# A change to a kernel

A Trainium2 kernel in raw Bass for eight cores. Each change is traced through the code before it is run; then its result is given, and at the end why.

## The inputs

From the reference program:

~~~python
kernel_name = 'mk_macaron_d2_jaxref_r8_d034b1'
~~~

The reference program's inputs, by name, type and shape, before any split over the cores:

~~~text
L0_attn_x: float32 [8, 256, 128]
L0_attn_Wqkv: float32 [384, 128]
L0_attn_Wproj: float32 [128, 128]
L0_attn_bproj: float32 [128]
L0_ffn_norm_g: float32 [128]
L0_ffn_norm_b: float32 [128]
L0_ffn_slot_g: float32 [128]
L0_ffn_slot_b: float32 [128]
L0_ffn_scale: float32 [1]
L0_ffn_slot_embeds: float32 [16, 64, 128]
L0_ffn_Wg: float32 [16, 128, 256]
L0_ffn_bg: float32 [16, 256]
L0_ffn_Wu: float32 [16, 128, 256]
L0_ffn_bu: float32 [16, 256]
L0_ffn_Wd: float32 [16, 256, 128]
L0_ffn_bd: float32 [16, 128]
L1_attn_Wq: float32 [128, 128]
L1_attn_Wk: float32 [128, 128]
L1_attn_Wv: float32 [128, 128]
L1_attn_Wo: float32 [128, 128]
L1_attn_bo: float32 [128]
L1_attn_proj: float32 [16, 32, 8]
L1_ffn_w1_w: float32 [512, 128]
L1_ffn_w1_s: float32 [512]
L1_ffn_w2_w: float32 [512, 128]
L1_ffn_w2_s: float32 [512]
L1_ffn_h1_w: float32 [512, 512]
L1_ffn_h1_s: float32 [512]
L1_ffn_h2_w: float32 [512, 512]
L1_ffn_h2_s: float32 [512]
L1_ffn_w3_w: float32 [128, 512]
L1_ffn_w3_s: float32 [128]
~~~

## The kernel

This version passes the check below. Parts that the changes do not touch are left out, as marked.

~~~python
from contextlib import ExitStack
import concourse.bass as bass
import concourse.mybir as mybir
import numpy as np
ALU = mybir.AluOpType
ACT = mybir.ActivationFunctionType
F32 = mybir.dt.float32
F32R = mybir.dt.float32r
BF16 = mybir.dt.bfloat16
I32 = mybir.dt.int32
AX_X = mybir.AxisListType.X
AX_XY = mybir.AxisListType.XY
P = 128
CORES, SEQ, D = 8, 256, 128
PER = SEQ // P
EXPERTS, SLOTS, FE = 16, 64, 256
NSLOT = EXPERTS * SLOTS
ST = NSLOT // P
BANKS_L = ST // 2
EW = 3 * FE
W_BIAS, W_DOWN, PAIR = 2 * EW, 2 * EW + 2 * FE, 2 * EW + 2 * FE + D
HEADS, HD = 16, 8
FEAT = 32
HF = HEADS * FEAT
FG = HF // P
HG = HEADS // FG
QK_BANKS = ((0, 6), (1, 3))
NORM_BANK = (3, 2, 3, 3)
PHI_BANK = ((0, 1), (4, 5))
VA = HG * HD + HG
HID = 512
HK = HID // P
W12, H1 = 2 * HID, 2 * HID + HK * HID
H2 = H1 + HK * HID
FFW = H2 + HK * D
LOW = H2 // ST
LN_EPS = 1e-5
ATT_EPS = 1e-6
QK_SCALE = HD ** -0.5
MIXTURE_TILES = 13056
SLOT_BANK = (2, 3)
DISP_BANK = (4, 5, 6, 4)
SUM_BANK = (7, 5, 7, 5)
ROWS_BY = ("PPAA", "VVAA")
TOKENS = PER * D
CHECKS = (2, 3, 5, 6)
LEAD = 4
WARM = {"start": 18, "slots": 2, "m0": 10, "la_features": 2, "la_kv": 2, "la_sums": 3, "la": 0, "m1": 10, "f0": 4, "fa_sums": 3, "fa": 8}
STAGES = ("m0", "la", "m1", "f0", "fa", "f1")
BEFORE = dict(zip(STAGES, ("ld",) + STAGES[:-1]))
LN_TOTALS = dict(moments=2 * PER, var=PER, rstd=PER, z=PER, zturned=PER)
MOE_TOTALS = dict(
    LN_TOTALS, zt0=1, zt1=1, affine=1, z_full=1, logits=BANKS_L, max_s=BANKS_L, exp=ST, rz=1, disp_turned=BANKS_L,
    disp_a=BANKS_L // 2, disp_b=BANKS_L // 2, slots=BANKS_L, slots_t=BANKS_L, max_part=PER, max_turned=1, negmax_n=1, shifted=BANKS_L,
    comb=BANKS_L, gate_up=ST, biased=ST, gelu=ST, hmid=ST, hturned=ST, hmid_t=ST, down=ST, eout=ST, combined=PER, zcol=PER)
FFN_TOTALS = dict(
    LN_TOTALS, zhi=PER, zlo=PER, gate=HK, up=HK, silu=HK, mixed=HK, hidden0=HK, hidden1=HK, whole1=HK, whole2=HK, last=PER,
    **{f"{part}{layer}": HK for part in ("hi", "lo") for layer in range(2)})
TOTALS = {"m1": MOE_TOTALS, "f1": FFN_TOTALS}
EARLY = {}
LATE = {}
def columns(table, parts):
    at = 0
    for name, width in parts:
        table[name] = slice(at, at + width)
        at += width
    return at
N_EARLY = columns(EARLY, (("ident", P), ("norm_g", 1), ("norm_b", 1), ("slot_g", 1), ("slot_b", 1), ("scale", 1)))
N_LATE = columns(LATE, (("wqkv", 3 * D), ("wproj", D), ("headmask", D), ("bproj", D), ("bo", D), ("fw", 4 * D),
                        ("wqk_rows", 2 * D), ("proj_bd", HF), ("featmask", VA), ("ffn_s", 4 * HK), ("w3_s", D), ("headcols", HEADS)))
def as32(ap):
    return ap.bitcast(F32)
def build(nc, ins, out):
    with ExitStack() as ctx:
        def sb(name, shape, dtype=F32, scope=ctx):
            return scope.enter_context(nc.sbuf_tensor(name, shape, dtype))
        sems = {}
        def sem(name):
            stage, _, what = name.partition("_")
            if stage in ("m0", "m1", "f0", "f1") and what != "x":
                name = f"{stage[0]}_{what}"
            if name not in sems:
                sems[name] = ctx.enter_context(nc.semaphore(name))
            return sems[name]
        def earlier(name):
            stage, _, what = name.partition("_")
            return TOTALS[stage][what] if stage in TOTALS and what != "x" else 0
        def reached(name, value):
            return sem(name), value + earlier(name)
        class Steps:
            def __init__(self, name):
                self.sem, self.n = sem(name), earlier(name)
            def step(self):
                self.n += 1
                return self.sem, 1
        first = sb("first", [P, TOKENS + N_EARLY])
        x = first[:, 0:TOKENS].rearrange("p (i d) -> p i d", i=PER)
# ... lines 98 to 111 left out
        qk_feat = sb("qk_feat", [P, 2, HF])
        ffw = sb("ffw", [P, FFW])
        ffw_hi = sb("ffw_hi", [P, H2], F32R)
        differs = sb("differs", [P, LOW])
        inexact_sum = sb("inexact_sum", [P, ST])
# ... lines 117 to 125 left out
        z_gained = sb("z_gained", [P, PER, D], F32, moe)
        gate_up = sb("gate_up", [P, LEAD, 2 * FE], F32, moe)
        disp_t = sb("disp_t", [P, ST, SEQ], F32, moe)
        disp = sb("disp", [P, BANKS_L, PER, 2 * P], F32, moe)
# ... lines 130 to 135 left out
        slots_t = sb("slots_t", [P, NSLOT], F32, moe)
        gate = sb("gate", [P, 2, FE], F32, moe)
        hmid = sb("hmid", [P, 2, FE], F32, moe)
        hmid_t = sb("hmid_t", [P, 2, FE], F32, moe)
# ... lines 140 to 164 left out
        fa_o = sb("fa_o", [P, PER, D], F32, fav)
        fa_ot = sb("fa_ot", [P, SEQ], F32, fav)
        fav.close()
        beyond = ExitStack()
        sb("mixture_tiles", [P, MIXTURE_TILES], F32, beyond)
        experts = ExitStack()
        wx = sb("wx", [P, ST, PAIR], F32, experts)
        experts.close()
        ffn = ExitStack()
        fz_hi = sb("fz_hi", [P, SEQ], F32R, ffn)
        fz_lo = sb("fz_lo", [P, SEQ], F32R, ffn)
        silu_out = sb("silu_out", [P, HK, SEQ], F32, ffn)
        act_whole = sb("act_whole", [P, 3, HK, SEQ], F32, ffn)
        act_hi = sb("act_hi", [P, 2, HK, SEQ], F32R, ffn)
        act_lo = sb("act_lo", [P, 2, HK, SEQ], F32R, ffn)
        ffn.close()
        beyond.close()
        ps = ctx.enter_context(nc.psum_tensor("ps", [P, 8, 512], F32))
        block = ctx.enter_context(nc.Block())
        def half(i):
            return slice(i * P, i * P + P)
        def lt(name):
            return late[:, LATE[name]]
        def early_col(name):
            return early[:, EARLY[name]]
        slot_rows = disp[:].rearrange("p k i n -> p (k i n)")[:, 0:NSLOT].rearrange("p (t d) -> p t d", t=ST)
        SH = ST // 2
        def rows_of(h, engine):
            return [h * SH + j for j in range(SH) if ROWS_BY[h][j] == engine]
        @block.sync
        def _(sp):
            for h in range(2):
                sp.dma_start(slot_rows[:, h * SH:h * SH + SH, :].rearrange("p t d -> p (t d)"), ins["slot_embeds"][h])\
                    .then_inc(sem(f"ld_slots{h}"), 16)
            for t in range(ST):
                sp.dma_start(wx[:, t, :], ins["wx"][t]).then_inc(sem(f"ld_pair{t}"), 16)
            sp.dma_start(late[:], ins["late"]).then_inc(sem("ld_late"), 16)
            sp.dma_start(ffw[:], ins["ffw"]).then_inc(sem("ld_ffw"), 16)
            view = out.rearrange("(t p) d -> p t d", p=P)
            sp.wait_ge(sem("f1_x"), 1)
            sp.dma_start(view[:, 0, :], x[:, 0, :]).then_inc(sem("stored"), 16)
            sp.wait_ge(sem("stored"), 16 * PER)
        @block.gpsimd
        def _(pool):
            def reciprocal_deviation(st):
                for i in range(PER):
                    pool.wait_ge(*reached(f"{st}_var", i + 1))
                    pool.tensor_tensor(rstd[st][:, i:i + 1], var[st][:, i:i + 1], half_power[:, 0:1], ALU.pow).then_inc(sem(f"{st}_rstd"), 1)
            def affine_rows(st):
                gain, bias = (norm_rows[:, k * D:k * D + D].unsqueeze(1).broadcast_to([P, PER, D]) for k in range(2))
                if st == "m0":
                    pool.wait_ge(sem("ld_rows"), 16)
                pool.wait_ge(*reached(f"{st}_z", PER))
                pool.tensor_tensor(z_gained[:], z[st][:], gain, ALU.mult).then_inc(sem(f"{st}_affine"), 1)
                pool.wait_ge(*reached(f"{st}_affine", 1))
                pool.tensor_tensor(z_full[:], z_gained[:], bias, ALU.add).then_inc(sem(f"{st}_z_full"), 1)
            def with_bias(st, k, name):
                pool.wait_ge(sem(f"{BEFORE[st]}_x"), PER)
                if k == 0:
                    pool.wait_ge(sem("ld_late"), 16)
                pool.tensor_tensor(x_bias[:, k], x[:], lt(name).unsqueeze(1).broadcast_to([P, PER, D]), ALU.add)\
                    .then_inc(sem(f"{st}_xbias"), 1)
            pool.memset(half_power[:], -0.5).then_inc(sem("pool_const"), 1)
            pool.wait_ge(sem("pool_const"), 1)
            def slot_deviation(h):
                pool.wait_ge(sem("slot_var"), h + 1)
                cut = slice(h * SH, h * SH + SH)
                pool.tensor_tensor(slot_r[:, 1, cut], slot_r[:, 0, cut], half_power[:, 0:SH], ALU.pow).then_inc(sem("slot_rstd"), 1)
            def slot_norms(h):
                pool.wait_ge(sem("slot_shift"), h + 1)
                for t in rows_of(h, "P"):
                    pool.tensor_scalar(slot_rows[:, t, :], slot_rows[:, t, :], slot_r[:, 1, t:t + 1], slot_stat[:, t, 0:1], ALU.mult, ALU.add)\
                        .then_inc(sem(f"slot_normP{h}"), 1)
            slot_deviation(0)
# ... lines 239 to 243 left out
            pool.wait_ge(sem("ld_late"), 16)
            pool.dma_start(ffw_hi[:], ins["ffw"][:, 0:H2]).then_inc(sem("ffw_hi"), 16)
            reciprocal_deviation("la")
            with_bias("la", 0, "bproj")
            pool.wait_ge(sem("w3_half"), 1)
            w3 = ffw[:, H2:].rearrange("p (k d) -> p k d", k=HK)
            pool.wait_ge(sem("ld_ffw"), 16)
            pool.tensor_tensor(w3, w3, w3_half[:].unsqueeze(1).broadcast_to([P, HK, D]), ALU.mult).then_inc(sem("w3_scaled"), 1)
# ... lines 252 to 258 left out
        def _(pe):
            def turn(dst, src):
                return pe.transpose(dst, src, ident)
            def keep_clock(bank, n):
                for _ in range(n):
                    pe.matmul(ps[:, bank, :], zeros[:, 0:P], zeros[:], start=True, stop=True, skip_group_check=True)
            def turn_tokens(st, banks):
                for i in range(PER):
                    pe.wait_ge(*reached(f"{st}_z", i + 1))
                    turn(ps[:, banks[i], 0:P], z[st][:, i, :])\
                        .then_inc(sem(f"{st}_zturned"), 1)
            def turn_slot_rows(h):
                for j in range(SH):
                    who = ROWS_BY[h][j]
                    pe.wait_ge(sem(f"slot_norm{who}{h}"), ROWS_BY[h][:j + 1].count(who))
                    mm = turn(ps[:, SLOT_BANK[h], half(j)], slot_rows[:, h * SH + j, :])
                mm.then_inc(sem("slot_turned"), 1)
            def moe_tensor(st):
# ... lines 277 to 299 left out
                def dispatch_ready(k):
                    pe.wait_ge(*reached(f"{st}_disp_b" if k < 2 else f"{st}_disp_a", k % 2 + 1))
                def turn_dispatch(k):
                    pe.wait_ge(*reached(f"{st}_exp", 2 * k + 2))
                    if k == 3:
                        dispatch_ready(0)
                    for i in range(PER):
                        for h in range(2):
                            mm = turn(ps[:, DISP_BANK[k], i * SEQ + h * P:i * SEQ + h * P + P], disp_t[:, 2 * k + h, half(i)])
                    mm.then_inc(sem(f"{st}_disp_turned"), 1)
                def slots(k):
                    dispatch_ready(k)
                    if k == 0:
                        pe.wait_ge(*reached(f"{st}_z_full", 1))
                    if k >= 2:
                        pe.wait_ge(*reached(f"{st}_slots_t", k - 1))
                    for i in range(PER):
                        mm = pe.matmul(ps[:, SUM_BANK[k], 0:2 * P], z_full[:, i, :], disp[:, k, i, :], start=i == 0, stop=i == PER - 1)
                    mm.then_inc(sem(f"{st}_slots"), 1)
# ... lines 319 to 340 left out
                def gate_and_up(t):
                    pe.wait_ge(*reached(f"{st}_slots_t", BANKS_L if t == 1 else t // 2 + 1))
                    if t >= 2:
                        pe.wait_ge(*reached(f"{st}_biased", t - 1))
                    if st == "m0":
                        pe.wait_ge(sem(f"ld_pair{t}"), 16)
                    for e in range(2):
                        mm = pe.matmul(ps[e * SLOTS:e * SLOTS + SLOTS, 4 + t % 2, :], slots_t[:, t * P + e * SLOTS:t * P + e * SLOTS + SLOTS],
                                       wx[:, t, e * EW:e * EW + 2 * FE], start=True, stop=True)
                    mm.then_inc(sem(f"{st}_gate_up"), 1)
                def turn_hidden(t):
                    pe.wait_ge(*reached(f"{st}_hmid", t + 1))
                    if t < 2:
                        pe.wait_ge(*reached(f"{st}_comb", t + 1))
                    else:
                        pe.wait_ge(*reached(f"{st}_hmid_t", t - 1))
                    for f in range(2):
                        mm = turn(ps[:, t % 2, half(f)], hmid[:, t % 2, half(f)])
                    mm.then_inc(sem(f"{st}_hturned"), 1)
# ... lines 360 to 372 left out
                def combine(t):
                    pe.wait_ge(*reached(f"{st}_eout", t + 1))
                    if t == 0:
                        pe.wait_ge(*reached(f"{st}_comb", BANKS_L))
                        pe.wait_ge(*reached(f"{st}_slots_t", BANKS_L))
                        if st == "m0":
                            pe.wait_ge(sem("twos"), 1)
                    for i in range(PER):
                        mm = pe.matmul(ps[:, 6 + i, 0:D + 1], comb[:, t, half(i)], eout[:, t, 0:D + 1], start=t == 0, stop=t == ST - 1)
                        if t == ST - 1:
                            mm.then_inc(sem(f"{st}_combined"), 1)
# ... lines 384 to 400 left out
            def linear_attention_tensor(st):
                turn_tokens(st, (0, 7))
                pe.wait_ge(sem("ld_late"), 16)
                wqkv = lt("wqkv")
                for k, bank in ((1, 2), (0, 1), (2, 3)):
                    if k == 0:
                        pe.matmul(ps[:, bank, 0:SEQ], wqkv[:, 0:D], la_zt[:], start=True, stop=True).then_inc(sem(f"{st}_queries"), 1)
                        continue
                    for i in range(PER):
                        pe.wait_ge(sem(f"{st}_zt"), i + 1)
                        mm = pe.matmul(ps[:, bank, half(i)], la_zt[:, half(i)], wqkv[:, k * D:k * D + D], start=True, stop=True)
                    mm.then_inc(sem(f"{st}_keys" if k == 1 else f"{st}_values"), 1)
                keep_clock(5, WARM["la_features"])
                pe.wait_ge(sem(f"{st}_kfeat"), 1)
# ... lines 415 to 419 left out
                keep_clock(5, WARM["la_kv"])
                pe.wait_ge(sem(f"{st}_qfeat"), 1)
                pe.wait_ge(sem(f"{st}_kv"), 2)
                for i in range(PER):
                    pe.matmul(ps[:, 4 + i, 0:D + HEADS], la_feat[:, 1, half(i)], la_kv[:], start=True, stop=True).then_inc(sem(f"{st}_sums"), 1)
                keep_clock(6, WARM["la_sums"])
                for i in range(PER):
                    pe.wait_ge(sem(f"{st}_o"), i + 1)
                    turn(ps[:, 2 + i, 0:P], la_o[:, i, :]).then_inc(sem(f"{st}_oturned"), 1)
                for i in range(PER):
                    pe.wait_ge(sem(f"{st}_ot"), i + 1)
                    pe.matmul(ps[:, 7 * i, 0:D], la_ot[:, half(i)], lt("wproj"), start=True, stop=True).then_inc(sem(f"{st}_projected"), 1)
                for k, bank in QK_BANKS:
                    pe.matmul(ps[:, bank, :], lt("wqk_rows")[:, k * D:k * D + D], lt("proj_bd"), start=True, stop=True).then_inc(sem("qk_feat_ps"), 1)
                keep_clock(1, WARM[st])
            def ffn_tensor(st):
                def network(exact):
                    w = ffw_hi if exact else ffw
                    view = (lambda ap: ap) if exact else as32
                    turn_tokens(st, (6, 7))
                    pe.wait_ge(*reached(f"{st}_zhi", PER))
                    for o in range(HK):
                        for bank, block in ((o, o), (4 + o, HK + o)):
                            pe.matmul(ps[:, bank, 0:SEQ], w[:, half(block)], view(fz_hi[:]), start=True, stop=False, skip_group_check=True)
                        pe.wait_ge(*reached(f"{st}_zlo", PER))
                        for bank, block, name in ((o, o, "gate"), (4 + o, HK + o, "up")):
                            pe.matmul(ps[:, bank, 0:SEQ], w[:, half(block)], view(fz_lo[:]), start=False, stop=True, skip_group_check=True)\
                                .then_inc(sem(f"{st}_{name}"), 1)
                    for layer in range(2):
                        def product(k, part, o):
                            at = (W12, H1)[layer] + k * HID + o * P
                            return pe.matmul(ps[:, 4 * layer + o, 0:SEQ], w[:, at:at + P], view(part[:, layer, k, :]),
                                             start=k == 0 and part is act_hi, stop=k == HK - 1 and part is act_lo, skip_group_check=True)
                        first = ((0, "hi"), (0, "lo"), (1, "hi")) if layer == 0 else ((0, "hi"), (1, "hi"), (0, "lo"))
                        for k, name in first + ((1, "lo"), (2, "hi"), (2, "lo")):
                            pe.wait_ge(*reached(f"{st}_{name}{layer}", k + 1))
                            for o in range(HK):
                                if (k, name) == (0, "hi"):
                                    pe.wait_ge(*reached(f"{st}_silu" if layer == 0 else f"{st}_mixed", o + 1))
                                product(k, act_hi if name == "hi" else act_lo, o)
                        pe.wait_ge(*reached(f"{st}_hi{layer}", HK))
                        pe.wait_ge(*reached(f"{st}_lo{layer}", HK))
                        for o in range(HK):
                            product(HK - 1, act_hi, o)
                            product(HK - 1, act_lo, o).then_inc(sem(f"{st}_hidden{layer}"), 1)
                if st == "f0":
                    pe.wait_ge(sem("inexact"), 1)
                    pe.wait_ge(sem("ffw_hi"), 16)
                any_low = pe.value_load(inexact[:], min_val=0, max_val=1)
                with pe.If(any_low != 0):
                    network(False)
                with pe.If(any_low == 0):
                    network(True)
                if st == "f0":
                    pe.wait_ge(sem("w3_scaled"), 1)
                for k in range(HK):
                    pe.wait_ge(*reached(f"{st}_whole2", k + 1))
                    for i in range(PER):
                        mm = pe.matmul(ps[:, i, 0:D], act_whole[:, 2, k, half(i)], ffw[:, H2 + k * D:H2 + k * D + D], start=k == 0, stop=k == HK - 1)
                        if k == HK - 1:
                            mm.then_inc(sem(f"{st}_last"), 1)
                if st != "f1":
                    keep_clock(2, WARM[st])
            def favor_tensor(st):
                fw = lt("fw")
                def transposed(k, tokens, bank):
                    pe.matmul(ps[:, bank, tokens], fw[:, k * D:k * D + D], fa_zt[:, tokens], start=True, stop=True).then_inc(sem(f"{st}_qk"), 1)
                def features(a):
                    pe.matmul(ps[:, 4 + a, :], fa_zt[:, half(a % 2)], qk_feat[:, a // 2, :], start=True, stop=True).then_inc(sem(f"{st}_xw"), 1)
                def norms(k, tiles):
                    for i in tiles:
                        for r in range(2):
                            at = i * P + r * 64
                            mm = pe.matmul(ps[r * 64:r * 64 + 64, NORM_BANK[2 * k + i], i * HEADS:i * HEADS + HEADS], fa_sq[:, k, at:at + 64],
                                           lt("headcols"), start=True, stop=True)
                    mm.then_inc(sem(f"{st}_norms"), 1)
                turn_tokens(st, (6, 7))
                pe.wait_ge(sem(f"{st}_zt"), 1)
                transposed(0, half(0), 0)
                features(0)
# ... lines 500 to 506 left out
                for i in range(PER):
                    mm = pe.matmul(ps[:, 1, half(i)], fa_zt[:, half(i)], fw[:, 2 * D:3 * D], start=True, stop=True)
                mm.then_inc(sem(f"{st}_vrows"), 1)
                norms(0, (1,))
# ... lines 511 to 519 left out
                for i in range(PER):
                    pe.matmul(ps[:, 2, 0:FG * VA], fa_eps[:], va[:, i, :], start=i == 0, stop=False, skip_group_check=True)
                for i in range(PER):
                    pe.wait_ge(sem(f"{st}_exp"), i + 1)
                    for g in range(FG):
                        for r in range(2):
                            at = g * P + r * 64
                            mm = pe.matmul(ps[r * 64:r * 64 + 64, 2, g * VA:g * VA + VA], fa_phi[:, i, at:at + 64],
                                           fa_v[:, i, g, :], start=False, stop=i == PER - 1, skip_group_check=True)
                mm.then_inc(sem(f"{st}_kv_sums"), 1)
                for i in range(PER):
# ... lines 531 to 536 left out
                for i in range(PER):
                    for side in range(2):
                        pe.wait_ge(sem(f"{st}_phit{side}"), i + 1)
                    for g in range(FG):
                        for r in range(2):
# ... lines 542 to 548 left out
                for i in range(PER):
                    pe.wait_ge(sem(f"{st}_ot"), i + 1)
                    pe.matmul(ps[:, 4 + i, 0:D], fa_ot[:, half(i)], fw[:, 3 * D:4 * D], start=True, stop=True).then_inc(sem(f"{st}_projected"), 1)
                keep_clock(3, WARM[st])
            for st in STAGES:
                {"m": moe_tensor, "l": linear_attention_tensor, "f": ffn_tensor}[st[0]](st) if st != "fa" else favor_tensor(st)
        @block.scalar
        def _(act):
            def moe_scalar(st):
                def exponentials(k):
                    act.wait_ge(*reached(f"{st}_max_s", k + 1))
                    for h in range(2):
                        t = 2 * k + h
                        act.activation(disp_t[:, t, :], ps[:, k, h * SEQ:h * SEQ + SEQ], ACT.Exp, bias=negmax_s[:, t:t + 1],
                                       accum_out=zsum_s[:, t:t + 1]).then_inc(sem(f"{st}_exp"), 1)
                def dispatch(k):
                    act.wait_ge(*reached(f"{st}_disp_turned", k + 1))
                    act.copy(disp[:, k].rearrange("p i n -> p (i n)"), ps[:, DISP_BANK[k], :]).then_inc(sem(f"{st}_disp_a"), 1)
                def slots_out(k):
                    act.wait_ge(*reached(f"{st}_slots", k + 1))
                    act.copy(slots_t[:, 2 * k * P:2 * k * P + 2 * P], ps[:, SUM_BANK[k], 0:2 * P]).then_inc(sem(f"{st}_slots_t"), 1)
                def combine_weights(k):
                    act.wait_ge(*reached(f"{st}_shifted", k + 1))
                    act.activation(comb[:, 2 * k:2 * k + 2, :].rearrange("p t n -> p (t n)"), ps[:, k, :], ACT.Exp).then_inc(sem(f"{st}_comb"), 1)
# ... lines 573 to 578 left out
                def slot_norms(h):
                    act.wait_ge(sem("slot_shift"), h + 1)
                    for t in rows_of(h, "A"):
                        act.activation(slot_rows[:, t, :], slot_rows[:, t, :], ACT.Identity, bias=slot_stat[:, t, 0:1], scale=slot_r[:, 1, t:t + 1])\
                            .then_inc(sem(f"slot_normA{h}"), 1)
                def slots_turned_out(h):
                    act.wait_ge(sem("slot_turned"), h + 1)
                    act.activation(slot_t[:, h * 512:h * 512 + 512], ps[:, SLOT_BANK[h], :], ACT.Identity,
                                   bias=slot_col[:, 1:2], scale=slot_col[:, 0:1]).then_inc(sem("slot_t"), 1)
                def tokens_out(i):
                    act.wait_ge(*reached(f"{st}_zturned", i + 1))
                    act.activation(zt[:, half(i)], ps[:, 4 + i, 0:P], ACT.Identity, bias=early_col("norm_b"), scale=early_col("norm_g"))\
                        .then_inc(sem(f"{st}_zt{i}"), 1)
                if st == "m0":
# ... lines 593 to 596 left out
                    slot_norms(1)
                else:
                    tokens_out(0)
                for k in range(BANKS_L):
# ... lines 601 to 607 left out
                for k in range(BANKS_L):
                    combine_weights(k)
                act.preload_act_table(ACT.Gelu)
                def gelu(t):
                    act.wait_ge(*reached(f"{st}_biased", t + 1))
                    if t >= 2:
                        act.wait_ge(*reached(f"{st}_hmid", t - 1))
                    act.activation(gate[:, t % 2, :], gate_up[:, t % LEAD, 0:FE], ACT.Gelu).then_inc(sem(f"{st}_gelu"), 1)
                gelu(0)
                for t in range(ST):
# ... lines 618 to 623 left out
                if st == "m1":
                    act.preload_act_table(ACT.Silu)
                else:
                    act.preload_act_table(ACT.Exp)
            def linear_attention_scalar(st):
                for i in range(PER):
                    act.wait_ge(sem(f"{st}_zturned"), i + 1)
                    act.copy(la_zt[:, half(i)], ps[:, 7 * i, 0:P]).then_inc(sem(f"{st}_zt"), 1)
                act.wait_ge(sem(f"{st}_keys"), 1)
                act.activation(la_exp[:, 0, :], ps[:, 2, 0:SEQ], ACT.Exp).then_inc(sem(f"{st}_kexp"), 1)
                act.wait_ge(sem(f"{st}_queries"), 1)
                act.activation(la_exp[:, 1, :], ps[:, 1, 0:SEQ], ACT.Exp).then_inc(sem(f"{st}_qexp"), 1)
                act.wait_ge(sem(f"{st}_values"), 1)
                act.copy(la_v[:, :, 0:D], ps[:, 3, 0:SEQ].rearrange("p (i c) -> p i c", i=PER)).then_inc(sem(f"{st}_v"), 1)
                for i in range(PER):
                    act.wait_ge(sem(f"{st}_oturned"), i + 1)
                    act.copy(la_ot[:, half(i)], ps[:, 2 + i, 0:P]).then_inc(sem(f"{st}_ot"), 1)
                for k, bank in QK_BANKS:
                    act.wait_ge(sem("qk_feat_ps"), k + 1)
                    act.mul(qk_feat[:, k, :], ps[:, bank, :], QK_SCALE).then_inc(sem("qk_feat"), 1)
            def ffn_scalar(st):
                for i in range(PER):
                    act.wait_ge(*reached(f"{st}_zturned", i + 1))
                    act.copy(fz_hi[:, half(i)], ps[:, 6 + i, 0:P]).then_inc(sem(f"{st}_zhi"), 1)
                scales = lt("ffn_s")
                def silu(o):
                    act.wait_ge(*reached(f"{st}_gate", o + 1))
                    act.activation(silu_out[:, o, :], ps[:, o, 0:SEQ], ACT.Silu, scale=scales[:, o:o + 1]).then_inc(sem(f"{st}_silu"), 1)
                def rounded(o):
                    act.wait_ge(*reached(f"{st}_mixed", o + 1))
                    act.copy(act_hi[:, 0, o, :], act_whole[:, 0, o, :]).then_inc(sem(f"{st}_hi0"), 1)
                for o in range(HK - 1):
                    silu(o)
                rounded(0)
                silu(HK - 1)
                for o in range(1, HK):
                    rounded(o)
                act.preload_act_table(ACT.Gelu)
                for layer in range(2):
                    for o in range(HK):
                        act.wait_ge(*reached(f"{st}_hidden{layer}", o + 1))
                        scale = scales[:, (2 + layer) * HK + o:(2 + layer) * HK + o + 1]
                        if layer == 0:
                            act.activation(act_hi[:, 1, o, :], ps[:, o, 0:SEQ], ACT.Gelu, scale=scale).then_inc(sem(f"{st}_hi1"), 1)
                        act.activation(act_whole[:, layer + 1, o, :], ps[:, 4 * layer + o, 0:SEQ], ACT.Gelu, scale=scale)\
                            .then_inc(sem(f"{st}_whole{layer + 1}"), 1)
                if st == "f0":
                    act.preload_act_table(ACT.Exp)
            def favor_scalar(st):
                for i in range(PER):
                    act.wait_ge(sem(f"{st}_zturned"), i + 1)
                    act.copy(fa_zt[:, half(i)], ps[:, 6 + i, 0:P]).then_inc(sem(f"{st}_zt"), 1)
                for n, (k, tokens, bank) in enumerate(((0, half(0), 0), (0, half(1), 1), (1, slice(0, SEQ), 0))):
                    act.wait_ge(sem(f"{st}_qk"), n + 1)
                    act.activation(fa_sq[:, k, tokens], ps[:, bank, tokens], ACT.Square, scale=QK_SCALE * 0.5 ** 0.5).then_inc(sem(f"{st}_sq"), 1)
                def exponentials(tiles):
                    for a in tiles:
                        act.wait_ge(sem(f"{st}_sub"), a + 1)
                        act.activation(fa_phi[:, a, :], fa_phi[:, a, :], ACT.Exp, scale=rstd[st][:, a % PER:a % PER + 1]).then_inc(sem(f"{st}_exp"), 1)
                for i in range(PER):
                    act.wait_ge(sem(f"{st}_rstd"), i + 1)
                exponentials((0,))
                act.wait_ge(sem(f"{st}_vrows"), 1)
                for i in range(PER):
                    act.mul(fa_v[:, i, :, 0:HG * HD], ps[:, 1, half(i)].rearrange("p (g d) -> p g d", g=FG), rstd[st][:, i:i + 1])\
                        .then_inc(sem(f"{st}_v"), 1)
                exponentials((1,))
                exponentials(range(PER, 2 * PER))
                for i in range(PER):
                    act.wait_ge(sem(f"{st}_phi_turned"), 2 * i + 1)
                    act.activation(fa_phit[:, i, 0:FG // 2].rearrange("p g n -> p (g n)"), ps[:, PHI_BANK[i][0], 0:2 * P], ACT.Identity, bias=fa_eps[:, 0:1])\
                        .then_inc(sem(f"{st}_phit0"), 1)
                act.preload_act_table(ACT.Silu)
                for i in range(PER):
                    act.wait_ge(sem(f"{st}_oturned"), i + 1)
                    act.copy(fa_ot[:, half(i)], ps[:, i, 0:P]).then_inc(sem(f"{st}_ot"), 1)
            for st in STAGES:
                {"m": moe_scalar, "l": linear_attention_scalar, "f": ffn_scalar}[st[0]](st) if st != "fa" else favor_scalar(st)
            act.wait_ge(sem("f1_x"), PER)
            act.dma_start(out.rearrange("(t p) d -> p t d", p=P)[:, 1, :], x[:, 1, :]).then_inc(sem("stored"), 16)
        @block.vector
        def _(dve):
            def normalise(st):
                go = Steps(f"{st}_moments")
                a, b = (1.0 + LN_EPS, LN_EPS * LN_EPS) if st[0] == "m" else (1.0, LN_EPS)
                for i in range(PER):
                    dve.wait_ge(sem(f"{BEFORE[st]}_x"), i + 1)
                    dve.bn_stats(bn[st][:, i, :], x[:, i, :]).then_inc(*go.step())
                    dve.wait_ge(go.sem, go.n)
                    dve.bn_aggr(mom[st][:, i, :], bn[st][:, i, :]).then_inc(*go.step())
                    dve.wait_ge(go.sem, go.n)
                    if st == "fa":
                        dve.tensor_scalar(z[st][:, i, :], x[:, i, :], mom[st][:, i, 0:1], None, ALU.subtract).then_inc(sem(f"{st}_z"), 1)
                    dve.tensor_scalar(var[st][:, i:i + 1], mom[st][:, i, 1:2], a, b, ALU.mult, ALU.add).then_inc(sem(f"{st}_var"), 1)
            def scaled(st):
                for i in range(PER):
                    dve.wait_ge(*reached(f"{st}_rstd", i + 1))
                    dve.tensor_scalar(z[st][:, i, :], x[:, i, :], mom[st][:, i, 0:1], rstd[st][:, i:i + 1], ALU.subtract, ALU.mult)\
                        .then_inc(sem(f"{st}_z"), 1)
            def first_moments():
                go = Steps("m0_moments")
                dve.wait_ge(sem("ld_first"), 16)
                for i in range(PER):
                    dve.bn_stats(bn["m0"][:, i, :], x[:, i, :]).then_inc(*go.step())
                for i in range(PER):
                    dve.wait_ge(go.sem, i + 1)
                    dve.bn_aggr(mom["m0"][:, i, :], bn["m0"][:, i, :]).then_inc(*go.step())
                dve.wait_ge(go.sem, go.n)
                dve.tensor_scalar(var["m0"][:], mom["m0"][:, :, 1], 1.0 + LN_EPS, LN_EPS * LN_EPS, ALU.mult, ALU.add).then_inc(sem("m0_var"), PER)
            def slot_statistics(h):
                dve.wait_ge(sem(f"ld_slots{h}"), 16)
                for t in range(h * SH, h * SH + SH):
                    dve.bn_stats(slot_stat[:, t, 2:8], slot_rows[:, t, :]).then_inc(sem(f"slot_steps{h}"), 1)
            def slot_moments(h):
                for t in range(h * SH, h * SH + SH):
                    dve.wait_ge(sem(f"slot_steps{h}"), t - h * SH + 1)
                    dve.bn_aggr(slot_stat[:, t, 0:2], slot_stat[:, t, 2:8]).then_inc(sem(f"slot_steps{h}"), 1)
                dve.wait_ge(sem(f"slot_steps{h}"), 2 * SH)
                cut = slice(h * SH, h * SH + SH)
                dve.tensor_scalar(slot_r[:, 0, cut], slot_stat[:, cut, 1], LN_EPS, None, ALU.add).then_inc(sem("slot_var"), 1)
            def slots_turned_out(h):
                dve.wait_ge(sem("slot_turned"), h + 1)
                dve.wait_ge(sem("slot_col"), 2)
                dve.tensor_scalar(slot_t[:, h * 512:h * 512 + 512], ps[:, SLOT_BANK[h], :], slot_col[:, 0:1], slot_col[:, 1:2], ALU.mult, ALU.add)\
                    .then_inc(sem("slot_t"), 1)
            def token_out(st, i):
                dve.wait_ge(*reached(f"{st}_zturned", i + 1))
                dve.tensor_scalar(zt[:, half(i)], ps[:, 4 + i, 0:P], early_col("norm_g"), early_col("norm_b"), ALU.mult, ALU.add)\
                    .then_inc(sem(f"{st}_zt{i}"), 1)
            def logit_maximum(st, k):
                dve.wait_ge(*reached(f"{st}_logits", k + 1))
                dve.tensor_reduce(negmax_s[:, 2 * k:2 * k + 2], ps[:, k, :].rearrange("p (t n) -> p t n", t=2), AX_X, ALU.max, negate=True)\
                    .then_inc(sem(f"{st}_max_s"), 1)
            def slot_norms(h):
                dve.wait_ge(sem("slot_shift"), h + 1)
                for t in rows_of(h, "V"):
                    dve.tensor_scalar(slot_rows[:, t, :], slot_rows[:, t, :], slot_r[:, 1, t:t + 1], slot_stat[:, t, 0:1], ALU.mult, ALU.add)\
                        .then_inc(sem(f"slot_normV{h}"), 1)
            def slot_shift(h):
                dve.wait_ge(sem("slot_rstd"), h + 1)
                cut = slice(h * SH, h * SH + SH)
                dve.scalar_tensor_tensor(slot_stat[:, cut, 0], slot_stat[:, cut, 0], -1.0, slot_r[:, 1, cut], ALU.mult, ALU.mult)\
                    .then_inc(sem("slot_shift"), 1)
            def slot_columns():
                dve.wait_ge(sem("ld_first"), 16)
                for k, name in enumerate(("slot_g", "slot_b")):
                    dve.tensor_tensor(slot_col[:, k:k + 1], early_col(name), early_col("scale"), ALU.mult).then_inc(sem("slot_col"), 1)
            def inexact_weights(u):
                if u == 0:
                    dve.wait_ge(sem("ld_ffw"), 16)
                    dve.wait_ge(sem("ffw_hi"), 16)
                else:
                    dve.wait_ge(sem("inexact_sum"), u)
                part = slice(u * LOW, u * LOW + LOW)
                dve.scalar_tensor_tensor(differs[:], ffw[:, part], 1.0, as32(ffw_hi[:, part]), ALU.mult, ALU.not_equal,
                                         accum_out=inexact_sum[:, u:u + 1]).then_inc(sem("inexact_sum"), 1)
            def moe_vector(st):
# ... lines 781 to 816 left out
                def biased(t):
                    if t == 0:
                        dve.wait_ge(*reached(f"{st}_rz", 1))
                    dve.wait_ge(*reached(f"{st}_gate_up", t + 1))
                    if t >= LEAD:
                        dve.wait_ge(*reached(f"{st}_hmid", t - LEAD + 1))
                    dve.scalar_tensor_tensor(gate_up[:, t % LEAD, :], ps[:, 4 + t % 2, :], rz_s[:, t:t + 1], wx[:, t, W_BIAS:W_DOWN], ALU.mult, ALU.add)\
                        .then_inc(sem(f"{st}_biased"), 1)
                def mix(t):
                    dve.wait_ge(*reached(f"{st}_gelu", t + 1))
                    if t >= 2:
                        dve.wait_ge(*reached(f"{st}_hturned", t - 1))
                    dve.tensor_tensor(hmid[:, t % 2, :], gate_up[:, t % LEAD, FE:2 * FE], gate[:, t % 2, :], ALU.mult).then_inc(sem(f"{st}_hmid"), 1)
                def experts_out(t):
                    dve.wait_ge(*reached(f"{st}_down", t + 1))
                    dve.tensor_tensor(eout[:, t, 0:D], ps[:, 2 + t % 2, 0:D], wx[:, t, W_DOWN:PAIR], ALU.add).then_inc(sem(f"{st}_eout"), 1)
                if st == "m1":
                    for u in range(1, ST - len(CHECKS)):
# ... lines 835 to 861 left out
                for i in range(PER):
                    dve.wait_ge(*reached(f"{st}_zcol", i + 1))
                    dve.scalar_tensor_tensor(x[:, i, :], ps[:, 6 + i, 0:D], zcol[:, i:i + 1], x[:, i, :], ALU.mult, ALU.add).then_inc(sem(f"{st}_x"), 1)
            def linear_attention_vector(st):
                def features(k, src):
                    dve.wait_ge(sem(f"{st}_kexp" if k == 0 else f"{st}_qexp"), 1)
                    dve.tensor_scalar(la_min[:, k, :], la_exp[:, k, :], 1.0, None, ALU.min).then_inc(sem(f"{st}_min"), 1)
                    dve.wait_ge(sem(f"{st}_min"), k + 1)
                    dve.scalar_tensor_tensor(la_feat[:, k, :], src, 0.0, la_min[:, k, :], ALU.max, ALU.add)\
                        .then_inc(sem(f"{st}_kfeat" if k == 0 else f"{st}_qfeat"), 1)
                normalise(st)
                dve.wait_ge(sem("ld_late"), 16)
# ... lines 874 to 882 left out
                for i in range(PER):
                    dve.wait_ge(sem(f"{st}_sums"), i + 1)
                    dve.tensor_scalar(la_den[:, i, :], ps[:, 4 + i, D:D + HEADS], ATT_EPS, None, ALU.add).then_inc(*go.step())
                for i in range(PER):
                    dve.wait_ge(go.sem, i + 1)
                    dve.reciprocal(la_den[:, i, :], la_den[:, i, :]).then_inc(*go.step())
                for i in range(PER):
                    dve.wait_ge(go.sem, PER + i + 1)
                    dve.tensor_tensor(la_o[:, i, :].rearrange("p (h d) -> p h d", d=HD), ps[:, 4 + i, 0:D].rearrange("p (h d) -> p h d", d=HD),
                                      la_den[:, i, :].unsqueeze(2).broadcast_to([P, HEADS, HD]), ALU.mult).then_inc(sem(f"{st}_o"), 1)
                dve.wait_ge(sem(f"{st}_xbias"), 1)
                for i in range(PER):
                    dve.wait_ge(sem(f"{st}_projected"), i + 1)
                    dve.tensor_tensor(x[:, i, :], ps[:, 7 * i, 0:D], x_bias[:, 0, i, :], ALU.add).then_inc(sem(f"{st}_x"), 1)
            def ffn_vector(st):
                def low(layer, o, ready):
                    dve.wait_ge(*reached(f"{st}_hi{layer}", o + 1))
                    dve.wait_ge(*reached(f"{st}_{ready}", o + 1))
                    dve.tensor_tensor(act_lo[:, layer, o, :], act_whole[:, layer, o, :], as32(act_hi[:, layer, o, :]), ALU.subtract)\
                        .then_inc(sem(f"{st}_lo{layer}"), 1)
                normalise(st)
                scaled(st)
                for i in range(PER):
                    dve.wait_ge(*reached(f"{st}_zhi", i + 1))
                    dve.tensor_tensor(fz_lo[:, half(i)], ps[:, 6 + i, 0:P], as32(fz_hi[:, half(i)]), ALU.subtract).then_inc(sem(f"{st}_zlo"), 1)
                scales = lt("ffn_s")
                for o in range(HK):
                    dve.wait_ge(*reached(f"{st}_up", o + 1))
                    dve.wait_ge(*reached(f"{st}_silu", o + 1))
                    dve.scalar_tensor_tensor(act_whole[:, 0, o, :], ps[:, 4 + o, 0:SEQ], scales[:, HK + o:HK + o + 1], silu_out[:, o, :],
                                             ALU.mult, ALU.mult).then_inc(sem(f"{st}_mixed"), 1)
                    if o >= 1:
                        low(0, o - 1, "mixed")
                low(0, HK - 1, "mixed")
                for o in range(HK):
                    low(1, o, "whole1")
                for i in range(PER):
                    dve.wait_ge(*reached(f"{st}_last", i + 1))
                    dve.tensor_tensor(x[:, i, :], ps[:, i, 0:D], x[:, i, :], ALU.add).then_inc(sem(f"{st}_x"), 1)
            def favor_vector(st):
                def by_head(ap):
                    return ap.rearrange("p (h m) -> p h m", m=FEAT)
                def maximum(a):
                    dve.wait_ge(sem(f"{st}_xw"), a + 1)
                    dve.tensor_reduce(fa_max[:, a, :], by_head(ps[:, 4 + a, :]), AX_X, ALU.max).then_inc(sem(f"{st}_max"), 1)
                def shift(a):
                    i = a % PER
                    dve.wait_ge(sem(f"{st}_max"), a + 1)
                    dve.wait_ge(sem(f"{st}_norms"), min(a + 1, 3))
                    dve.wait_ge(sem(f"{st}_rstd"), i + 1)
                    dve.scalar_tensor_tensor(fa_shift[:, a, :], ps[:, NORM_BANK[a], i * HEADS:i * HEADS + HEADS], rstd[st][:, i:i + 1],
                                             fa_max[:, a, :], ALU.mult, ALU.add).then_inc(sem(f"{st}_shift"), 1)
                def subtract(a):
                    dve.wait_ge(sem(f"{st}_shift"), a + 1)
                    dve.tensor_tensor(by_head(fa_phi[:, a, :]), by_head(ps[:, 4 + a, :]),
                                      fa_shift[:, a, :].unsqueeze(2).broadcast_to([P, HEADS, FEAT]), ALU.subtract).then_inc(sem(f"{st}_sub"), 1)
                normalise(st)
                dve.memset(fa_v[:, :, :, HG * HD:], 1.0).then_inc(sem("fa_const"), 1)
                dve.memset(fa_eps[:], ATT_EPS).then_inc(sem("fa_const"), 1)
                for tiles in ((0,), (1,), (2, 3)):
                    for step in (maximum, shift, subtract):
                        for a in tiles:
                            step(a)
                dve.wait_ge(sem(f"{st}_kv_sums"), 1)
                dve.tensor_tensor(fa_kv[:], ps[:, 2, 0:FG * VA].rearrange("p (g v) -> p g v", g=FG), lt("featmask").unsqueeze(1).broadcast_to([P, FG, VA]),
                                  ALU.mult).then_inc(sem(f"{st}_kv"), 1)
                go = Steps(f"{st}_divide")
                sums = [ps[:, 6 + i, 0:FG * VA].rearrange("p (g v) -> p g v", g=FG) for i in range(PER)]
                den = [fa_den[:, i, :].rearrange("p (g h) -> p g h", g=FG) for i in range(PER)]
                for i in range(PER):
                    dve.wait_ge(sem(f"{st}_phi_turned"), 2 * i + 2)
                    dve.tensor_scalar(fa_phit[:, i, FG // 2:].rearrange("p g n -> p (g n)"), ps[:, PHI_BANK[i][1], 0:2 * P], ATT_EPS, None, ALU.add)\
                        .then_inc(sem(f"{st}_phit1"), 1)
                for i in range(PER):
                    dve.wait_ge(sem(f"{st}_sums"), i + 1)
                    dve.tensor_scalar(den[i], sums[i][:, :, HG * HD:], ATT_EPS * FEAT, None, ALU.add).then_inc(*go.step())
                    dve.wait_ge(go.sem, go.n)
                    dve.reciprocal(fa_den[:, i, :], fa_den[:, i, :]).then_inc(*go.step())
                    dve.wait_ge(go.sem, go.n)
                    dve.tensor_tensor(fa_o[:, i, :].rearrange("p (g h d) -> p g h d", g=FG, h=HG),
                                      sums[i][:, :, 0:HG * HD].rearrange("p g (h d) -> p g h d", h=HG),
                                      den[i].unsqueeze(3).broadcast_to([P, FG, HG, HD]), ALU.mult).then_inc(sem(f"{st}_o"), 1)
                dve.wait_ge(sem(f"{st}_xbias"), 1)
                for i in range(PER):
                    dve.wait_ge(sem(f"{st}_projected"), i + 1)
                    dve.tensor_tensor(x[:, i, :], ps[:, 4 + i, 0:D], x_bias[:, 1, i, :], ALU.add).then_inc(sem(f"{st}_x"), 1)
            for st in STAGES:
                {"m": moe_vector, "l": linear_attention_vector, "f": ffn_vector}[st[0]](st) if st != "fa" else favor_vector(st)
def arrange(a):
    f = np.float32
# ... lines 973 to 1005 left out
def kernel(**inputs):
# ... lines 1007 to 1014 left out
    ins = {k[3:]: nc.dram_tensor(k, v.shape, F32, kind="ExternalInput").ap() for k, v in maps[0].items()}
    out = nc.dram_tensor("out_0", (SEQ, D), F32, kind="ExternalOutput").ap()
# ... lines 1017 to 1020 left out
~~~

## The check

Each version is built for the chip and then run in the instruction-level simulator with its race detector on. The run must end, and the outputs must be finite and agree with the reference within bounds. A version can fail by a data race, a semaphore race, a deadlock, NaN or inf, wrong values, a read of memory that it has not written, or a refusal by the build. The simulator fills memory that was never written with NaN and refuses most reads of bytes that still belong to an earlier tile.

## Change 1, to the kernel above

~~~diff
--- before.py
+++ after.py
@@ -54,7 +54,7 @@
     disp_a=BANKS_L // 2, disp_b=BANKS_L // 2, slots=BANKS_L, slots_t=BANKS_L, max_part=PER, max_turned=1, negmax_n=1, shifted=BANKS_L,
     comb=BANKS_L, gate_up=ST, biased=ST, gelu=ST, hmid=ST, hturned=ST, hmid_t=ST, down=ST, eout=ST, combined=PER, zcol=PER)
 FFN_TOTALS = dict(
-    LN_TOTALS, zhi=PER, zlo=PER, gate=HK, up=HK, silu=HK, mixed=HK, hidden0=HK, hidden1=HK, whole1=HK, whole2=HK, last=PER,
+    LN_TOTALS, zhi=PER, zlo=PER, gate_up=HK, silu=HK, mixed=HK, hidden0=HK, hidden1=HK, whole1=HK, whole2=HK, last=PER,
     **{f"{part}{layer}": HK for part in ("hi", "lo") for layer in range(2)})
 TOTALS = {"m1": MOE_TOTALS, "f1": FFN_TOTALS}
 EARLY = {}
@@ -183,6 +183,10 @@
         block = ctx.enter_context(nc.Block())
         def half(i):
             return slice(i * P, i * P + P)
+        def gate_or_up(side, o):
+            return ps[:, o, SEQ * side:SEQ * side + SEQ]
+        def hidden(layer, o):
+            return ps[:, 4 * (1 - layer) + o, 0:SEQ]
         def lt(name):
             return late[:, LATE[name]]
         def early_col(name):
@@ -438,24 +442,26 @@
                     view = (lambda ap: ap) if exact else as32
                     turn_tokens(st, (6, 7))
                     pe.wait_ge(*reached(f"{st}_zhi", PER))
-                    for o in range(HK):
-                        for bank, block in ((o, o), (4 + o, HK + o)):
-                            pe.matmul(ps[:, bank, 0:SEQ], w[:, half(block)], view(fz_hi[:]), start=True, stop=False, skip_group_check=True)
+                    for pair in range(HK // 2):
+                        for o in (2 * pair, 2 * pair + 1):
+                            for side in range(2):
+                                pe.matmul(gate_or_up(side, o), w[:, half(side * HK + o)], view(fz_hi[:]), start=True, stop=False, skip_group_check=True)
                         pe.wait_ge(*reached(f"{st}_zlo", PER))
-                        for bank, block, name in ((o, o, "gate"), (4 + o, HK + o, "up")):
-                            pe.matmul(ps[:, bank, 0:SEQ], w[:, half(block)], view(fz_lo[:]), start=False, stop=True, skip_group_check=True)\
-                                .then_inc(sem(f"{st}_{name}"), 1)
+                        for o in (2 * pair, 2 * pair + 1):
+                            for side in range(2):
+                                mm = pe.matmul(gate_or_up(side, o), w[:, half(side * HK + o)], view(fz_lo[:]), start=False, stop=True, skip_group_check=True)
+                            mm.then_inc(sem(f"{st}_gate_up"), 1)
                     for layer in range(2):
                         def product(k, part, o):
                             at = (W12, H1)[layer] + k * HID + o * P
-                            return pe.matmul(ps[:, 4 * layer + o, 0:SEQ], w[:, at:at + P], view(part[:, layer, k, :]),
+                            return pe.matmul(hidden(layer, o), w[:, at:at + P], view(part[:, layer, k, :]),
                                              start=k == 0 and part is act_hi, stop=k == HK - 1 and part is act_lo, skip_group_check=True)
                         first = ((0, "hi"), (0, "lo"), (1, "hi")) if layer == 0 else ((0, "hi"), (1, "hi"), (0, "lo"))
                         for k, name in first + ((1, "lo"), (2, "hi"), (2, "lo")):
                             pe.wait_ge(*reached(f"{st}_{name}{layer}", k + 1))
                             for o in range(HK):
-                                if (k, name) == (0, "hi"):
-                                    pe.wait_ge(*reached(f"{st}_silu" if layer == 0 else f"{st}_mixed", o + 1))
+                                if (k, name) == (0, "hi") and layer == 1:
+                                    pe.wait_ge(*reached(f"{st}_mixed", o + 1))
                                 product(k, act_hi if name == "hi" else act_lo, o)
                         pe.wait_ge(*reached(f"{st}_hi{layer}", HK))
                         pe.wait_ge(*reached(f"{st}_lo{layer}", HK))
@@ -475,7 +481,7 @@
                 for k in range(HK):
                     pe.wait_ge(*reached(f"{st}_whole2", k + 1))
                     for i in range(PER):
-                        mm = pe.matmul(ps[:, i, 0:D], act_whole[:, 2, k, half(i)], ffw[:, H2 + k * D:H2 + k * D + D], start=k == 0, stop=k == HK - 1)
+                        mm = pe.matmul(ps[:, 4 + i, 0:D], act_whole[:, 2, k, half(i)], ffw[:, H2 + k * D:H2 + k * D + D], start=k == 0, stop=k == HK - 1)
                         if k == HK - 1:
                             mm.then_inc(sem(f"{st}_last"), 1)
                 if st != "f1":
@@ -647,25 +653,24 @@
                     act.copy(fz_hi[:, half(i)], ps[:, 6 + i, 0:P]).then_inc(sem(f"{st}_zhi"), 1)
                 scales = lt("ffn_s")
                 def silu(o):
-                    act.wait_ge(*reached(f"{st}_gate", o + 1))
-                    act.activation(silu_out[:, o, :], ps[:, o, 0:SEQ], ACT.Silu, scale=scales[:, o:o + 1]).then_inc(sem(f"{st}_silu"), 1)
+                    act.wait_ge(*reached(f"{st}_gate_up", o + 1))
+                    act.activation(silu_out[:, o, :], gate_or_up(0, o), ACT.Silu, scale=scales[:, o:o + 1]).then_inc(sem(f"{st}_silu"), 1)
                 def rounded(o):
                     act.wait_ge(*reached(f"{st}_mixed", o + 1))
                     act.copy(act_hi[:, 0, o, :], act_whole[:, 0, o, :]).then_inc(sem(f"{st}_hi0"), 1)
-                for o in range(HK - 1):
+                silu(0)
+                for o in range(1, HK):
                     silu(o)
-                rounded(0)
-                silu(HK - 1)
-                for o in range(1, HK):
-                    rounded(o)
+                    rounded(o - 1)
+                rounded(HK - 1)
                 act.preload_act_table(ACT.Gelu)
                 for layer in range(2):
                     for o in range(HK):
                         act.wait_ge(*reached(f"{st}_hidden{layer}", o + 1))
                         scale = scales[:, (2 + layer) * HK + o:(2 + layer) * HK + o + 1]
                         if layer == 0:
-                            act.activation(act_hi[:, 1, o, :], ps[:, o, 0:SEQ], ACT.Gelu, scale=scale).then_inc(sem(f"{st}_hi1"), 1)
-                        act.activation(act_whole[:, layer + 1, o, :], ps[:, 4 * layer + o, 0:SEQ], ACT.Gelu, scale=scale)\
+                            act.activation(act_hi[:, 1, o, :], hidden(0, o), ACT.Gelu, scale=scale).then_inc(sem(f"{st}_hi1"), 1)
+                        act.activation(act_whole[:, layer + 1, o, :], hidden(layer, o), ACT.Gelu, scale=scale)\
                             .then_inc(sem(f"{st}_whole{layer + 1}"), 1)
                 if st == "f0":
                     act.preload_act_table(ACT.Exp)
@@ -907,9 +912,8 @@
                     dve.tensor_tensor(fz_lo[:, half(i)], ps[:, 6 + i, 0:P], as32(fz_hi[:, half(i)]), ALU.subtract).then_inc(sem(f"{st}_zlo"), 1)
                 scales = lt("ffn_s")
                 for o in range(HK):
-                    dve.wait_ge(*reached(f"{st}_up", o + 1))
                     dve.wait_ge(*reached(f"{st}_silu", o + 1))
-                    dve.scalar_tensor_tensor(act_whole[:, 0, o, :], ps[:, 4 + o, 0:SEQ], scales[:, HK + o:HK + o + 1], silu_out[:, o, :],
+                    dve.scalar_tensor_tensor(act_whole[:, 0, o, :], gate_or_up(1, o), scales[:, HK + o:HK + o + 1], silu_out[:, o, :],
                                              ALU.mult, ALU.mult).then_inc(sem(f"{st}_mixed"), 1)
                     if o >= 1:
                         low(0, o - 1, "mixed")
@@ -918,7 +922,7 @@
                     low(1, o, "whole1")
                 for i in range(PER):
                     dve.wait_ge(*reached(f"{st}_last", i + 1))
-                    dve.tensor_tensor(x[:, i, :], ps[:, i, 0:D], x[:, i, :], ALU.add).then_inc(sem(f"{st}_x"), 1)
+                    dve.tensor_tensor(x[:, i, :], ps[:, 4 + i, 0:D], x[:, i, :], ALU.add).then_inc(sem(f"{st}_x"), 1)
             def favor_vector(st):
                 def by_head(ap):
                     return ap.rearrange("p (h m) -> p h m", m=FEAT)
~~~

### Trace

1. The hunks in order.
- `FFN_TOTALS`: `gate` and `up` become one entry, `gate_up=HK`.
- New helpers: `gate_or_up(side, o)` is bank `o`, columns 0:256 or 256:512. `hidden(layer, o)` is bank `4*(1-layer)+o`, columns 0:256.
- PE `network`: gate and up of one `o` share bank `o`. Work goes in pairs (0,1), (2,3), with one `gate_up` increment per `o`.
- PE layers: layer 0 moves to banks 4..7 and layer 1 to banks 0..3. The layer 0 wait on `silu` goes.
- PE last product: banks 0,1 become 4,5.
- ACT: `silu` waits on `gate_up`, `rounded` is interleaved with it, and the Gelu reads use `hidden`.
- DVE: the wait on `up` goes, the source is `gate_or_up(1, o)`, and the final add reads banks 4,5.

2. Semaphore counts. `sem("f0_gate_up")` maps to `f_gate_up`, apart from the MoE's `m_gate_up`. HK = 512/128 = 4. Each pair increments twice, so there are 4 increments per stage, in either branch of the `pe.If`. For f0, `earlier` gives 4 because `TOTALS` is keyed only by m1 and f1... 

5-line check of that claim: `earlier` looks up the stage in `TOTALS`, whose keys are m1 and f1, so f0 starts at 0 and f1 at 4. The preceding "for f0" is corrected to f1. f0's waits are 1..4, and f1's are 5..8. No name `f_gate` or `f_up` is waited on any more in the printed FFN code. Counts close.

3. Does the new ACT order deadlock with DVE? ACT runs silu(0), silu(1), rounded(0), silu(2), rounded(1), silu(3), rounded(2), rounded(3). DVE runs mixed(0), mixed(1), low(0,0), mixed(2), low(0,1), mixed(3), low(0,2), low(0,3).
- rounded(0) needs mixed ≥ 1, which needs silu ≥ 1: already issued.
- low(0,0) needs hi0 ≥ 1 from rounded(0), which precedes silu(2).
- mixed(2) needs silu(2), which follows rounded(0).
- The last, rounded(3), needs mixed 4, which needs silu(3), issued earlier.
PE needs only zhi and zlo for the first phase. No cycle.

4. The removed `up` wait: who orders the up columns before DVE reads them? The `gate_up` increment for `o` hangs on the side 1 matmul, the last of that `o`. The tensor engine page of the Trainium skill has matmuls complete in program order, so the increment covers both sides. silu(o) waits for it, and DVE waits for silu(o). The read of `gate_or_up(1, o)` is ordered.

5. Bank conflicts in the first phase. With gate and up in one bank, ACT reading columns 0:256 and PE writing 256:512 would collide. The increment comes after both sides of `o`, and PE then goes to bank o+1 and never returns in that phase. ACT's read of bank `o` finishes before DVE's read starts, by the `silu` wait. While PE writes banks 2,3 for pair 1, the readers are on banks 0,1, or on bank 2 once its own increment has come. Closed.

6. Layer 0 in banks 4..7: who read those last? Banks 6,7 held the turned tokens, read by ACT into `fz_hi` and by DVE into `fz_lo`. PE waited for `zlo` ≥ PER before the second pass, so both readers are done (DVE's read waits on `zhi`). Banks 4,5 belong to the preceding stage, whose printed readers lead to `x`. In fa they are the projections read by the final add, and `z` follows that add, so `zhi` covers it. The missing `silu` wait is not needed, because banks 0..3 are no longer written there.

7. Layer 1 in banks 0..3. Its first (0,"hi") product waits for `mixed` ≥ o+1 before each bank, and `mixed` follows `silu`. Both readers of bank `o` are done. The final product in banks 4,5 starts after `whole2` ≥ 1. Before that PE waited for `lo1` = 4, and low(1, o) waits for `whole1` o+1, so ACT's reads of banks 4..7 for layer 0 are finished. `keep_clock(2, 4)` follows `whole2` = 4, so bank 2 is free. In fa, `features(0)` writes bank 4 after `zt` ≥ 1, which follows `z` and the DVE add that read bank 4. The lines before later features are left out, so bank 5 is not followed further.

8. Are the accumulation bits still right? Lines for o = 0, hi pass:
`pe.matmul(gate_or_up(side, o), ..., start=True, stop=False, ...)` for side 0, then side 1, both in bank 0 over all 128 partitions (M = 128).
By the PSUM page of the Trainium skill, the first matmul of a group clears the written bits of the whole 2 KiB bank on the quadrants it writes, not just its own columns; a later matmul without that flag overwrites where the bit is clear.
- Side 0, start: bank 0 bits all cleared, then columns 0:256 set. Data = W_gate·z_hi.
- Side 1, start: bank 0 bits all cleared, columns 0:256 included, then 256:512 set. Data = W_up·z_hi. The gate's data remain, with clear bits.
- o = 1 does the same in bank 1.
- After `zlo`, side 0 with `start=False`: bits of 0:256 are clear, so W_gate·z_lo overwrites the hi product and sets the bits.
- Side 1 with `start=False`: bits of 256:512 are set, so it adds. Up is right.

9. Could something save the gate? The next trips touch other banks: o = 1 bank 1, pair 1 banks 2 and 3, ending with o = 3 in the same way. Nothing rewrites W_gate·z_hi. Both the exact and inexact branches run the same `network`. The original code kept one open group per bank, gate in `o` and up in `4 + o`, so this case is new. `skip_group_check=True` asks for no check of the groups, so a refusal over them is not indicated; the page says the chip raises no error either.

10. Size of the error. `fz_lo` is the turned token minus its F32R copy, a rounding residue. Gate pre-activations become W_gate times that residue, near zero, in all four blocks. Silu of near zero is near zero, `mixed` nearly vanishes, and the hidden layers receive almost nothing. All values are finite. The network's contribution is wrong in both f0 and f1, and `x` carries it to `out`. How wide the check's bounds are is not printed, but the loss is of the main term, not of the low part.

11. New operands: ACT and DVE read PSUM F32 slices of at most 256 columns inside one bank, each DVE instruction taking one PSUM tensor. Matmul outputs are at most 256 fp32 columns within a bank. All legal.

12. Weighing: ordering, counts and bank use close in the printed lines. The shared bank with two open groups, both started, loses the hi half of every gate on every schedule. Forecast: the run ends with finite values that disagree with the reference.

Verdict before the run: it gives wrong values (chance of passing: 8 in 100).

### Result

The version passed the check.

## Why change 1 passed

A near version failed with a data race:

~~~text
PsumBankConflict: PSUM bank conflict (core 0): PE WRITE(ps) and the earlier Activation READ(ps) both use PSUM bank 2, partitions 0-31, and nothing orders them: the earlier instruction is Activation instruction #93 and engine PE is only synchronized with Activation instructions through #92.
Prior Instruction I-1430 : ACT Activation wait:S[f_gate]>=3 out=[dt.float32@silu_out_set+512:[[1024, 128], [1, 256]]] in=[dt.float32@ps_set+1024:[[4096, 128], [1, 256]], 0, dt.float32@late_set+2214:[[2372, 128], [1, 1]], 0] func=ActivationFunctionType.Silu  update:S[f_silu]++1
[cut]
~~~

From that version to this one (the hunks that bear on the fault; one other is left out):

~~~diff
--- before.py
+++ after.py
@@ -184,6 +184,8 @@
         def half(i):
             return slice(i * P, i * P + P)
+        def gate_or_up(side, o):
+            return ps[:, o, SEQ * side:SEQ * side + SEQ]
         def hidden(layer, o):
-            return ps[:, 4 * layer + o, SEQ * (1 - layer):SEQ * (2 - layer)]
+            return ps[:, 4 * (1 - layer) + o, 0:SEQ]
         def lt(name):
             return late[:, LATE[name]]
@@ -443,11 +445,11 @@
                     for pair in range(HK // 2):
                         for o in (2 * pair, 2 * pair + 1):
-                            for bank, block in ((o, o), (4 + o, HK + o)):
-                                pe.matmul(ps[:, bank, 0:SEQ], w[:, half(block)], view(fz_hi[:]), start=True, stop=False, skip_group_check=True)
+                            for side in range(2):
+                                pe.matmul(gate_or_up(side, o), w[:, half(side * HK + o)], view(fz_hi[:]), start=True, stop=False, skip_group_check=True)
                         pe.wait_ge(*reached(f"{st}_zlo", PER))
                         for o in (2 * pair, 2 * pair + 1):
-                            for bank, block, name in ((o, o, "gate"), (4 + o, HK + o, "up")):
-                                pe.matmul(ps[:, bank, 0:SEQ], w[:, half(block)], view(fz_lo[:]), start=False, stop=True, skip_group_check=True)\
-                                    .then_inc(sem(f"{st}_{name}"), 1)
+                            for side in range(2):
+                                mm = pe.matmul(gate_or_up(side, o), w[:, half(side * HK + o)], view(fz_lo[:]), start=False, stop=True, skip_group_check=True)
+                            mm.then_inc(sem(f"{st}_gate_up"), 1)
                     for layer in range(2):
                         def product(k, part, o):
@@ -480,5 +482,5 @@
                     pe.wait_ge(*reached(f"{st}_whole2", k + 1))
                     for i in range(PER):
-                        mm = pe.matmul(ps[:, i, 0:D], act_whole[:, 2, k, half(i)], ffw[:, H2 + k * D:H2 + k * D + D], start=k == 0, stop=k == HK - 1)
+                        mm = pe.matmul(ps[:, 4 + i, 0:D], act_whole[:, 2, k, half(i)], ffw[:, H2 + k * D:H2 + k * D + D], start=k == 0, stop=k == HK - 1)
                         if k == HK - 1:
                             mm.then_inc(sem(f"{st}_last"), 1)
@@ -652,6 +654,6 @@
                 scales = lt("ffn_s")
                 def silu(o):
-                    act.wait_ge(*reached(f"{st}_gate", o + 1))
-                    act.activation(silu_out[:, o, :], ps[:, o, 0:SEQ], ACT.Silu, scale=scales[:, o:o + 1]).then_inc(sem(f"{st}_silu"), 1)
+                    act.wait_ge(*reached(f"{st}_gate_up", o + 1))
+                    act.activation(silu_out[:, o, :], gate_or_up(0, o), ACT.Silu, scale=scales[:, o:o + 1]).then_inc(sem(f"{st}_silu"), 1)
                 def rounded(o):
                     act.wait_ge(*reached(f"{st}_mixed", o + 1))
@@ -911,7 +913,6 @@
                 scales = lt("ffn_s")
                 for o in range(HK):
-                    dve.wait_ge(*reached(f"{st}_up", o + 1))
                     dve.wait_ge(*reached(f"{st}_silu", o + 1))
-                    dve.scalar_tensor_tensor(act_whole[:, 0, o, :], ps[:, 4 + o, 0:SEQ], scales[:, HK + o:HK + o + 1], silu_out[:, o, :],
+                    dve.scalar_tensor_tensor(act_whole[:, 0, o, :], gate_or_up(1, o), scales[:, HK + o:HK + o + 1], silu_out[:, o, :],
                                              ALU.mult, ALU.mult).then_inc(sem(f"{st}_mixed"), 1)
                     if o >= 1:
@@ -922,5 +923,5 @@
                 for i in range(PER):
                     dve.wait_ge(*reached(f"{st}_last", i + 1))
-                    dve.tensor_tensor(x[:, i, :], ps[:, i, 0:D], x[:, i, :], ALU.add).then_inc(sem(f"{st}_x"), 1)
+                    dve.tensor_tensor(x[:, i, :], ps[:, 4 + i, 0:D], x[:, i, :], ALU.add).then_inc(sem(f"{st}_x"), 1)
             def favor_vector(st):
                 def by_head(ap):
~~~

Layer 0's first products lost their `silu` wait: the condition is now `(k, name) == (0, "hi") and layer == 1`. That is safe only if layer 0 avoids the banks ACT still reads for Silu. `return ps[:, 4 * (1 - layer) + o, 0:SEQ]` puts layer 0 in banks 4..7.

The near version put it in bank `o`, columns 256:512, beside the gate. ACT runs silu(0), silu(1), rounded(0), silu(2), so `hi0` ≥ 1 orders PE only through rounded(0). The message fits: the read waits on `f_gate` ≥ 3, starts at `ps_set+1024` (bank 2) and is #93, with PE synchronized through #92. Its printed part does not name the PE instruction; likely it is layer 0's first product for o = 2. The rule, from the message and the PSUM page, is per bank and quadrant, so disjoint columns do not help.

Up moves into bank `o`, leaving 4..7 free. Layer 1 reuses 0..3 behind `mixed`. The last product uses `4 + i`, away from banks ACT still reads for `whole2`.

One disagreement remains. By the PSUM page, side 1's `start=True` clears the gate's bits, and the gate's low pass would overwrite. The check passed; bounds wide enough to hide the loss are not excluded. The chip was not run.

The trace in hindsight. Step 10, and the forecast in step 12 that rests on it, went wrong as a forecast of the check. Step 8 took `pe.matmul(gate_or_up(side, o), ..., start=True, stop=False` and applied the Trainium skill's measured bank-wide clearing to the simulator. It assumed, unchecked, that the simulator uses the same zero region. Its reading of the page is right and still stands as a warning for trn2. The printed code does not show the simulator's granularity; `skip_group_check=True` concerns a check, not the arithmetic. Step 10 moved from a lost main term to a failed check while admitting the bounds are not printed.

Step 2 first gave f0 an offset of 4; `TOTALS = {"m1": MOE_TOTALS, "f1": FFN_TOTALS}` gives 0, as its own correction says. Steps 6 and 7 did reach the real ordering risk and closed it with the right banks and waits; the column split of `hidden` that collides is the near version's, not part of the code that the trace had before it.

To carry over. When a PSUM wait is removed, check that the writer's new bank differs from every bank still being read, not just its columns. Two started groups interleaved in one bank on the same quadrants conflict with the PSUM page's zero region on trn2 even where the simulator's check passes.
